# A change to a kernel

A Trainium2 kernel in raw Bass. Each change is traced through the code before it is run; then its result is given, and at the end why.

## The inputs

The reference program's inputs, by name, type and shape:

~~~text
L0_attn_a_x: float32 [8, 512, 128]
L0_attn_a_Wq: float32 [128, 128]
L0_attn_a_bq: float32 [128]
L0_attn_a_Wk: float32 [128, 128]
L0_attn_a_bk: float32 [128]
L0_attn_a_Wv: float32 [128, 128]
L0_attn_a_bv: float32 [128]
L0_attn_a_Wo: float32 [128, 128]
L0_attn_a_bo: float32 [128]
L0_attn_a_rel_emb: float32 [32, 16]
L0_attn_b_Wq: float32 [128, 128]
L0_attn_b_bq: float32 [128]
L0_attn_b_Wk: float32 [128, 128]
L0_attn_b_bk: float32 [128]
L0_attn_b_Wv: float32 [128, 128]
L0_attn_b_bv: float32 [128]
L0_attn_b_Wp: float32 [128, 128]
L0_attn_b_bp: float32 [128]
L0_ffn_gate_w: float32 [128, 8]
L0_ffn_gate_b: float32 [8]
L0_ffn_w1: float32 [8, 128, 512]
L0_ffn_b1: float32 [8, 512]
L0_ffn_w2: float32 [8, 512, 128]
L0_ffn_b2: float32 [8, 128]
L0_ffn_ws1: float32 [128, 512]
L0_ffn_bs1: float32 [512]
L0_ffn_ws2: float32 [512, 128]
L0_ffn_bs2: float32 [128]
~~~

## The kernel

This version passes the check below. Parts that the changes do not touch are left out, as marked.

~~~python
from contextlib import ExitStack
import concourse.bass as bass
from concourse import mybir
F32 = mybir.dt.float32
F32R = mybir.dt.float32r
BF16 = mybir.dt.bfloat16
F16 = mybir.dt.float16
ALU = mybir.AluOpType
ACT = mybir.ActivationFunctionType
AX = mybir.AxisListType
P = 128
NB, SEQ, D = 8, 512, 128
KB = SEQ // P
NBLK = NB * KB
H, HD = 16, 8
HH = H // 2
NGRP = H // 4
E, NE, HID = 8, 9, 512
HC = HID // P
BUCKETS, MAX_DIST = 32, 128
NV = 3 * P
EPS = 1e-5
MASK = -1e30
# ... lines 24 to 32 stand in the diff
NEAR = TILE + FAR - 1
# ... lines 34 to 39 stand in the diff
TILES = ROUTED + NB
# ... lines 41 to 46 left out
    def __init__(self, nc, ctx, prefix, clear=False):
        self.nc, self.ctx, self.prefix, self.sems = nc, ctx, prefix, [] if clear else None
# ... lines 49 to 53 left out
    def sb(self, name, shape, dt=F32):
        return self.ctx.enter_context(self.nc.sbuf_tensor(f"{self.prefix}_{name}", shape, dt))
# ... lines 56 to 64 left out
        def sb(name, shape):
            return ctx.enter_context(nc.sbuf_tensor("gate_" + name, shape, F32))
        self.given = w["gate_w"], w["gate_b"]
# ... lines 68 to 70 left out
        self.rows = nc.dram_tensor("x_rows", (NB * SEQ, D), F32, kind="Internal").ap()
        self.cols = nc.dram_tensor("x_cols", (NB, P, SEQ), F32, kind="Internal").ap()
        self.loaded = ctx.enter_context(nc.semaphore("gate_loaded"))
class Weights:
    def __init__(self, nc, ctx):
        def sb(name, shape):
            return ctx.enter_context(nc.sbuf_tensor("held_" + name, shape, F32))
        self.of = {n: sb(n, [P, D]) for n in ("wq", "wk", "wv", "wo")}
        self.bias_q, self.bias_k = sb("bias_q", [P, 1]), sb("bias_k", [P, 1])
        self.bias_v, self.bias_o = sb("bias_v", [P, D]), sb("bias_o", [P, D])
        self.loaded, self.sets = ctx.enter_context(nc.semaphore("held_loaded")), 0
    def load(self, sp, w):
        self.sets += 1
        for n in ("wq", "wk", "wv", "wo"):
            sp.dma_start(self.of[n][:], w[n]).then_inc(self.loaded, 16)
        sp.dma_start(self.bias_q[:], w["bq"].unsqueeze(1)).then_inc(self.loaded, 16)
        sp.dma_start(self.bias_k[:], w["bk"].unsqueeze(1)).then_inc(self.loaded, 16)
        sp.dma_start(self.bias_v[:], w["bv"].partition_broadcast(P)).then_inc(self.loaded, 16)
        sp.dma_start(self.bias_o[:], w["bo"].partition_broadcast(P)).then_inc(self.loaded, 16)
# ... lines 90 to 94 left out
        self.given = rel_emb, onehot
        self.rel, self.hot = tile[:, 0:H], tile[:, H:].rearrange("b (t n) -> b t n", t=2)
        self.loaded = ctx.enter_context(nc.semaphore("relative_loaded"))
    def load(self, sp):
        sp.dma_start(self.rel, self.given[0]).then_inc(self.loaded, 16)
        sp.dma_start(self.hot, self.given[1].rearrange("t b n -> b t n")).then_inc(self.loaded, 16)
def load_constants(nc, ctx, x, resid, ident, identb, half_power, loaded, gate, held, w, relative):
    c = Core(nc, ctx, "init")
    zeroed, made = c.sem("zeroed"), c.sem("made")
    block = ctx.enter_context(nc.Block())
    rows = x.rearrange("b (k p) d -> p (b k) d", p=P)
    @block.sync
# ... lines 107 to 116 stand in the diff
        nc.gpsimd.memset(ident[:], 0.0).then_inc(zeroed, 1)
        nc.gpsimd.memset(identb[:], 0.0).then_inc(zeroed, 1)
        nc.gpsimd.memset(gate.tri[:], 1.0).then_inc(zeroed, 1)
        pool.wait_ge(zeroed, 3)
        for m in (ident, identb):
            nc.gpsimd.affine_select(out=m[:], in_=m[:], compare_op=ALU.not_equal, fill=1.0, base=0,
                                    pattern=[[-1, P]], channel_multiplier=1).then_inc(made, 1)
        nc.gpsimd.affine_select(out=gate.tri[:], in_=gate.tri[:], compare_op=ALU.is_gt, fill=0.0, base=0,
                                pattern=[[1, E], [-1, E]], channel_multiplier=0).then_inc(made, 1)
class RelativeTables:
    COPIES = 16
    def __init__(self, nc, c, given, psum, identb):
        self.nc, self.identb = nc, identb
        self.input, self.scratch = given
        self.keybias = c.sb("keybias", [P, H, NEAR], BF16)
        self.stack = c.sb("stack", [P, TILE], BF16)
        self.rowbias = c.sb("rowbias", [P, H, SEQ], BF16)
        self.far = c.sb("far", [H, 1])
# ... lines 135 to 149 stand in the diff
                          [[NV - 1, self.COPIES], [self.COPIES * NV, H], [1, width]])
# ... lines 151 to 163 stand in the diff
        nc.gpsimd.memset(self.stack[3 * TILE:, :], 0.0).then_inc(self.s["spare_zeroed"], 1)
        for t in range(3):
            at = slice(TILE * t, TILE * (t + 1))
            pool.wait_ge(self.s["spare_zeroed"], 2 + t)
            nc.gpsimd.tensor_copy(self.stack[at, :], self.identb[at, at]).then_inc(self.s["spare_zeroed"], 1)
# ... lines 169 to 174 left out
    def link(self, dve, ins):
        self.done += 1
        ins.then_inc(self.s["vec_chain"], 1)
        dve.wait_ge(self.s["vec_chain"], self.done)
    def make_vectors(self, dve):
        nc, vec = self.nc, self.vec
        dve.wait_ge(self.s["vec_full"], 2)
        self.link(dve, nc.vector.tensor_copy(self.far[:], self.up[0:H, NV - 1:NV]))
        for t, bank in enumerate((self.up, self.down)):
            ins = nc.vector.tensor_scalar(vec[:, t, :], bank[0:H, 0:NV], self.far[:, 0:1], SCALE, ALU.subtract, ALU.mult)
# ... lines 185 to 193 stand in the diff
        nc.vector.tensor_copy(parts[:, 2, :], vec[:, 0, :]).then_inc(self.s["vec_ready"], 1)
    def banks_free(self, pe):
        pe.wait_ge(self.s["vec_chain"], 2)
# ... lines 197 to 203 left out
        for at in range(0, P, TILE):
# ... lines 205 to 210 left out
class CausalTables:
    def __init__(self, nc, c, identb):
        self.nc, self.identb = nc, identb
# ... lines 214 to 222 stand in the diff
        nc.gpsimd.memset(self.rowmask[:], 0.0).then_inc(self.zeroed, 1)
# ... lines 224 to 231 left out
    def add_bias(self, bank, col, h, width):
        return self.nc.tensor.matmul(bank[:, col:col + P], self.identb[:], self.keymask[:], start=False, stop=True,
# ... lines 234 to 241 stand in the diff
        qs, ks = c.sb("qs", [P, H, SEQ], BF16), c.sb("ks", [P, H, SEQ], BF16)
# ... lines 243 to 254 left out
        qkp = [c.sb(f"qkp{i}", [P, 3, SEQ], BF16) for i in range(2)]
# ... lines 256 to 273 left out
            yg = c.sb("yg", [P, YG, 2, KB, D])
        row_ps = [c.bank(f"row{i}") for i in range(3)]
        col_ps = [c.bank(f"col{i}") for i in range(3)]
# ... lines 277 to 284 stand in the diff
        s = {n: c.sem(n) for n in names}
        block = ctx.enter_context(nc.Block())
        SLOTS = [(1, "turn_ctx", 3, "old"), (2, "turn_out", 0, "old"), (3, "project", 0, "old"), (4, "turn_x", 0, "new2"),
# ... lines 288 to 293 stand in the diff
        EARLY = 4
# ... lines 295 to 314 left out
        def batch_of(b, which):
# ... lines 316 to 337 stand in the diff
                sp.dma_start(max_rows(par, half), zeros).then_inc(s[f"half{half}_loaded{par}"], 16)
            def load_max(number, par, half, stored):
                sp.wait_ge(s["m_stored"], stored)
# ... lines 341 to 352 left out
            def step(b, like, base):
                par = like % 2
                if 0 <= like < NB:
# ... lines 356 to 366 stand in the diff
                        sp.wait_ge(s["col_full"], b * (3 * H) + 3 * HH)
# ... lines 368 to 375 left out
                next_weights(b * SPLITS + 1, like, 1)
# ... lines 377 to 383 stand in the diff
                    load_half(m, par, 1)
# ... lines 385 to 392 stand in the diff
            sp.wait_ge(s["rows_stored"], 16 * NB)
# ... lines 394 to 397 left out
        def _(pool):
            def step(b, like, base):
# ... lines 400 to 403 left out
                if 0 <= like + 2 < NB:
                    m = b + 2
                    normalise(m)
# ... lines 407 to 412 stand in the diff
                        split_weights(b * SPLITS - 1)
# ... lines 414 to 417 left out
                    for part in range(2):
                        for which in range(1 if like < 0 else 2):
                            pool.wait_ge(s[f"part_{'qk'[which]}"], m * 3 + part + 1)
                            src, dst = ((qk32, rest), (rest, qk32))[part]
                            nc.gpsimd.tensor_tensor(dst[which][:], src[which][:], qkp[which][:, part],
                                                    ALU.subtract).then_inc(s[f"rest_{'qk'[which]}"], 1)
                    if like == -2:
                        gather_rows(1, 1, 2)
                        tables.zero_far(pool)
                    pool.wait_ge(s["xn_ready"], m + 1)
                    for k in range(KB):
                        ins = nc.gpsimd.tensor_tensor(resid[:, bass.ds(m * KB + k, 1), :].squeeze(1),
# ... lines 430 to 446 left out
                nc.gpsimd.tensor_scalar(var_eps[:], meanvar[:, :, 1], EPS, None, ALU.add).then_inc(s["ln_eps"], 1)
                pool.wait_ge(s["ln_eps"], m + 1)
                nc.gpsimd.tensor_tensor(rstd[:], var_eps[:], half_power[:], ALU.pow).then_inc(s["ln_rstd"], 1)
# ... lines 450 to 471 left out
                def link(ins):
                    nonlocal count
                    count += 1
                    ins.then_inc(s["rank_chain"], 1)
                    pool.wait_ge(s["rank_chain"], count)
# ... lines 477 to 506 left out
        def _(pe):
            def products(b, h):
# ... lines 509 to 511 left out
                n = b + 1
# ... lines 513 to 519 stand in the diff
                            if x == 0 and not (b == 0 and h == 0):
                                pe.wait_ge(s["exp_done"], b * (3 * H) + 3 * (h - 1) + i + 1)
# ... lines 522 to 599 left out
            def step(b, like, base):
# ... lines 601 to 608 stand in the diff
                    if h == 0 and 0 <= like - 1 < NB:
# ... lines 610 to 617 left out
        def _(act):
# ... lines 619 to 661 left out
            def round_part(b, like, base, h):
                for which, first in ((0, 6), (1, 7)):
                    part = h - first + EARLY * (like < 0)
                    if not 0 <= part < 3:
                        continue
# ... lines 667 to 676 stand in the diff
# ... lines 677 to 688 left out
            run(step)
# ... lines 690 to 695 stand in the diff
                dve.wait_ge(s["ln_stats"], m + 1)
                if m > 0:
                    dve.wait_ge(s["xn_ready"], m)
# ... lines 699 to 719 left out
            def mix(n):
                if pending is None:
                    return
                dve.wait_ge(s[f"yg{n}_full"], 16 * 2 * KB)
                for r in range(2):
                    for k in range(KB):
                        at = KB * n + k
                        ins = nc.vector.scalar_tensor_tensor(resid[:, at, :], yg[:, n % YG, r, k, :], share[:, r, at:at + 1],
                                                             resid[:, at, :], ALU.mult, ALU.add)
                    ins.then_inc(s["mixed"], 1)
                    dve.wait_ge(s["mixed"], 2 * n + r + 1)
# ... lines 731 to 744 left out
                nc.vector.tensor_scalar(mparts[:, :, 0, :], src, -1.0, None, ALU.mult).then_inc(s["m_chain"], 1)
# ... lines 746 to 749 left out
                nc.vector.tensor_copy(mparts[:, :, 1, :], max_rest[:, 0]).then_inc(s["m_chain"], 1)
                dve.wait_ge(s["m_chain"], at + 3)
                nc.vector.tensor_tensor(max_rest[:, 1], max_rest[:, 0], mparts[:, :, 1, :], ALU.subtract).then_inc(s["m_chain"], 1)
                dve.wait_ge(s["m_chain"], at + 4)
                nc.vector.tensor_copy(mparts[:, :, 2, :], max_rest[:, 1]).then_inc(s["m_split"], 1)
# ... lines 755 to 800 left out
                    nc.vector.tensor_tensor(dst[1][:], src[1][:], qkp[1][:, part], ALU.subtract).then_inc(s["rest_k"], 1)
            MIX_AT = {0: 2, 4: 3, 6: 4, 9: 5, 13: 6}
            def prepare():
                for v in vaug:
                    nc.vector.memset(v[:, :, :, HD:32], 0.0).then_inc(s["v_set"], 1)
                dve.wait_ge(s["v_set"], 2)
                for v in vaug:
                    nc.vector.memset(v[:, :, :, HD:HD + 1], 1.0).then_inc(s["v_set"], 1)
# ... lines 809 to 816 stand in the diff
                        tables.make_vectors(dve)
# ... lines 818 to 850 left out
def ffn(nc, name, resid, ident, gate, w, yrows, wsplit, share, slotu, early, out=None, held=None, ahead=None):
    with ExitStack() as ctx:
# ... lines 853 to 858 left out
        gap, ratio, wsum = (c.sb(n, [P, NBLK]) for n in ("gap", "ratio", "wsum"))
        chosen = c.sb("chosen", [P, NBLK + 1, E], BF16)
        before, ones = c.sb("before", [P, P], BF16), c.sb("ones", [P, P], BF16)
# ... lines 862 to 864 left out
        tiles_of, first_of, end_of = (c.sb(n, [P, E]) for n in ("tiles_of", "first_of", "end_of"))
        pos = c.sb("pos", [P, NBLK, E])
        slot = c.sb("slot", [P, 2 * NBLK])
# ... lines 868 to 878 stand in the diff
# ... lines 879 to 882 left out
# ... lines 883 to 899 stand in the diff
            return slice(SEQ * b, SEQ * (b + 1))
# ... lines 901 to 904 left out
        def uses_of(i, n):
            return i // n + 1
        shared_at = 0 if early else ROUTED
        routed_at = NB if early else 0
# ... lines 909 to 918 stand in the diff
        def _(sp):
            sp.dma_start(xnT[:, tokens(0)], gate.cols[0]).then_inc(s["xT0_loaded"], 16)
            sp.dma_start(shared_w1[:].bitcast(F32), wsplit[0]).then_inc(s["shared_loaded"], 16)
# ... lines 922 to 966 left out
            for par in range(2):
                sp.wait_ge(s[f"y_stored{par}"], 16 * ((ROUTED + 1 - par) // 2))
            if out is not None:
# ... lines 970 to 976 stand in the diff
        def _(pool):
# ... lines 978 to 993 left out
# ... lines 994 to 1020 stand in the diff
# ... lines 1021 to 1042 left out
                    ids(q)
# ... lines 1044 to 1051 stand in the diff
                pe.wait_ge(s["made"], 1)
# ... lines 1053 to 1061 left out
            def order(q):
# ... lines 1063 to 1065 left out
                for j in range(CHUNK * q, CHUNK * (q + 1)):
                    if q in ACT_IDS:
                        pe.wait_ge(s["id_scaled"], CHUNK * ACT_IDS.index(q) + j - CHUNK * q + 1)
                    ins = nc.tensor.matmul(order_ps, lowhot[:, j, :], highid[:, j, :], start=(j == 0),
                                           stop=(j == 2 * NBLK - 1))
# ... lines 1071 to 1081 stand in the diff
                    return shared_w1, shared_w2
# ... lines 1083 to 1240 left out
        def _(dve):
            chained = [0]
            def link(ins):
                chained[0] += 1
                ins.then_inc(s["top_chain"], 1)
                dve.wait_ge(s["top_chain"], chained[0])
# ... lines 1247 to 1286 left out
            def experts():
                link(nc.vector.tensor_tensor(end_of[:], first_of[:], tiles_of[:], ALU.add))
                link(nc.vector.tensor_tensor(shares_of[:], end_of[:].unsqueeze(1).broadcast_to([P, ROUTED, E]), tile_no[:], ALU.is_le))
# ... lines 1290 to 1300 stand in the diff
                if i >= 2:
                    dve.wait_ge(s["hid_full"], HC * (i - 1))
                nc.vector.tensor_tensor(xl[i % 2][:], whole, xh[i % 2][:].bitcast(F32), ALU.subtract).then_inc(s["xl_ready"], 1)
            def split(i, k):
                if k in act_rounds(i):
                    dve.wait_ge(s["h_high"], rounds_before(i, k, True) + 1)
                else:
                    if i >= 2:
                        dve.wait_ge(s["out_full"], i - 1)
                    dve.wait_ge(s["gelu_done"], HC * i + k + 1)
                    nc.vector.tensor_copy(hh[i % 2][:, k, :], hid[k][:]).then_inc(s["h_high_odd"], 1)
                    dve.wait_ge(s["h_high_odd"], rounds_before(i, k, False) + 1)
                nc.vector.tensor_tensor(hl[i % 2][:, k, :], hid[k][:], hh[i % 2][:, k, :].bitcast(F32),
                                        ALU.subtract).then_inc(s["h_split"], 1)
            def bring_back(i):
                dve.wait_ge(s["back_full"], i + 1)
                if is_shared(i):
                    b = i - shared_at
                    rows = resid[:, blocks(b), :].rearrange("p k d -> p (k d)")
                    nc.vector.tensor_tensor(rows, back_ps[:], rows, ALU.add).then_inc(s["shared_added"], 1)
                else:
                    j = i - routed_at
# ... lines 1323 to 1340 stand in the diff
                for k in range(HC):
# ... lines 1342 to 1357 left out
            if early:
                for i in range(5, NB):
# ... lines 1360 to 1368 stand in the diff
                    low_part(tile_low)
# ... lines 1370 to 1382 stand in the diff
        resid = ctx.enter_context(nc.sbuf_tensor("resid", [P, NBLK, D], F32))
        ident = ctx.enter_context(nc.sbuf_tensor("ident", [P, P], F32))
        identb = ctx.enter_context(nc.sbuf_tensor("identb", [P, P], BF16))
        half_power = ctx.enter_context(nc.sbuf_tensor("half_power", [P, KB], F32))
        held = Weights(nc, ctx)
        share = ctx.enter_context(nc.sbuf_tensor("share", [P, 2, NBLK], F32))
        slotu = ctx.enter_context(nc.sbuf_tensor("slotu", [P, 2 * NBLK], mybir.dt.uint32))
# ... lines 1390 to 1405 stand in the diff
        ffn(nc, "g", resid, ident, gate, f, yrows, wsplit, share, slotu, False, out)
def distance_onehot():
# ... lines 1408 to 1413 left out
    bucket = np.where(n < exact, n, np.minimum(far, BUCKETS - 1))
# ... lines 1415 to 1428 stand in the diff
    import concourse.bacc as bacc
# ... lines 1430 to 1456 left out
    edge = given("edge", edge_rows()).bitcast(BF16)
    zeros = given("zeros", np.zeros((3, HH, SEQ // 2), np.float32)).bitcast(BF16)
# ... lines 1459 to 1462 left out
~~~

## The check

Each version is built for the chip and then run in the instruction-level simulator with its race detector on. The run must end, and the outputs must be finite and agree with the reference within bounds. A version can fail by a data race, a semaphore race, a deadlock, NaN or inf, wrong values, a read of memory that it has not written, or a refusal by the build. The simulator fills memory that was never written with NaN and refuses most reads of bytes that still belong to an earlier tile. The race detector takes semaphore waits and drains, with what follows from them, as order. Queue order serves between TensorE's matmuls and transposes, except in the row-tile case below; on another engine it does not order a compute instruction's write after an earlier compute instruction's read, whatever the distance. It also counts as data races, when nothing orders them, two engines on one PSUM bank and 32-partition quadrant, reads included; two matmuls from different row tiles of one tiling mode into one bank and quadrant; and two Pool instructions in which different Q7 cores both read or both write the same 16 partitions, the cores being counted from each operand's start partition. A wait on an engine's compute instruction covers its earlier compute instructions. Most reads of SBUF or PSUM bytes last written under another tensor's name are refused, padding included.

## Change 1, to the kernel above

~~~diff
--- before.py
+++ after.py
@@ -24,9 +24,10 @@
 SCALE = float(HD) ** -0.5
 QPARTS = [0, 0, 0, 1, 1, 2]
 KPARTS = [0, 1, 2, 0, 1, 0]
-TERMS = len(QPARTS)
+TERMS, PARTS = len(QPARTS), 3
+RUNS = [[(0, 0, 1, 3), (3, 1, 1, 2), (5, 2, 1, 1)], [(5, 0, 1, 1), (3, 0, 2, 1), (0, 0, 3, 1)]]
 ROWG = P // 2
-HALF_DMAS = 3
+HALF_DMAS = 7
 MROW = TERMS * HD
 FAR = 113
 TILE = 32
@@ -34,6 +35,7 @@
 CORNER, CORNERS = MROW + 3, KB * (P // TILE - 1)
 NPB = 8
 YG = 8
+XG = 8
 SPLITS = 3
 ROUTED = (2 * NB * SEQ + E * (SEQ - 1)) // SEQ
 SLOTB = ROUTED * KB
@@ -107,10 +109,9 @@
     def _(sp):
         sp.dma_start(resid[:, 0:KB, :], rows[:, 0:KB, :]).then_inc(loaded[0], 16)
         relative.load(sp)
-        held.load(sp, w)
-        sp.dma_start(resid[:, KB:, :], rows[:, KB:, :]).then_inc(loaded[1], 16)
-        sp.dma_start(gate.w[:], gate.given[0]).then_inc(gate.loaded, 16)
-        sp.dma_start(gate.b[:], gate.given[1].partition_broadcast(P)).then_inc(gate.loaded, 16)
+    @block.scalar
+    def _(act):
+        held.load(act, w)
     @block.gpsimd
     def _(pool):
         nc.gpsimd.memset(half_power[:], -0.5)
@@ -135,15 +136,11 @@
         self.vec = c.sb("vec", [H, 2, NV])
         self.parts = c.sb("parts", [H, 4, NV], BF16)
         self.up, self.down = psum
-        names = "vec_full vec_chain vec_ready stored row_spread key_spread far_zeroed spare_zeroed"
+        names = "vec_full vec_chain vec_ready row_vec_ready stored row_stored row_spread key_spread far_zeroed spare_zeroed"
         self.s, self.done = {n: c.sem(n) for n in names.split()}, 0
-    def store(self, sp):
-        sp.wait_ge(self.s["vec_ready"], 1)
+    def store(self, sp, t, sem):
         dst = self.scratch.rearrange("t h c n -> h t c n")
-        for t in range(4):
-            sp.dma_start(dst[:, t], self.parts[:, t, :].unsqueeze(1).broadcast_to([H, self.COPIES, NV])).then_inc(
-                self.s["stored"], 16)
-        sp.wait_ge(self.s["stored"], 64)
+        sp.dma_start(dst[:, t], self.parts[:, t, :].unsqueeze(1).broadcast_to([H, self.COPIES, NV])).then_inc(self.s[sem], 16)
     def spread(self, sp, t, tile, first, count, at, width, sem):
         for a in range(count // self.COPIES):
             src = bass.AP(self.scratch.tensor, t * H * self.COPIES * NV + P - 1 - self.COPIES * a,
@@ -151,13 +148,21 @@
             into = slice(first + self.COPIES * a, first + self.COPIES * (a + 1))
             sp.dma_start(tile[into, :, at:at + width], src).then_inc(self.s[sem], 16)
     def spread_rows(self, sp):
+        sp.wait_ge(self.s["row_vec_ready"], 1)
+        self.store(sp, 3, "row_stored")
+        sp.wait_ge(self.s["row_stored"], 16)
         self.spread(sp, 3, self.rowbias, 0, P, 2 * P, 2 * P, "row_spread")
     def spread_keys(self, sp):
+        sp.wait_ge(self.s["vec_ready"], 1)
+        for t in range(3):
+            self.store(sp, t, "stored")
+        sp.wait_ge(self.s["stored"], 48)
         for t in range(3):
             self.spread(sp, t, self.keybias, TILE * t, TILE, 0, NEAR, "key_spread")
+    def zero_rows(self, pool):
+        self.nc.gpsimd.memset(self.rowbias[:, :, 0:2 * P].bitcast(F32), 0.0).then_inc(self.s["far_zeroed"], 1)
     def zero_far(self, pool):
         nc = self.nc
-        nc.gpsimd.memset(self.rowbias[:, :, 0:2 * P], 0.0).then_inc(self.s["far_zeroed"], 1)
         pool.wait_ge(self.s["far_zeroed"], 1)
         nc.gpsimd.memset(self.keybias[3 * TILE:, :, :], 0.0).then_inc(self.s["spare_zeroed"], 1)
         pool.wait_ge(self.s["spare_zeroed"], 1)
@@ -185,9 +190,9 @@
         self.link(dve, ins)
         nc.vector.memset(vec[:, 0, 0:P - 1], MASK)
         self.link(dve, nc.vector.memset(vec[:, 1, 2 * P:], MASK))
+        nc.vector.tensor_copy(self.parts[:, 3, :], vec[:, 1, :]).then_inc(self.s["row_vec_ready"], 1)
     def make_parts(self, dve):
         nc, vec, parts = self.nc, self.vec, self.parts
-        nc.vector.tensor_copy(parts[:, 3, :], vec[:, 1, :])
         for t in range(2):
             self.link(dve, nc.vector.tensor_copy(parts[:, t, :], vec[:, 0, :]))
             self.link(dve, nc.vector.tensor_tensor(vec[:, 0, :], vec[:, 0, :], parts[:, t, :], ALU.subtract))
@@ -214,9 +219,9 @@
         self.keymask = c.sb("keymask", [P, P], BF16)
         self.rowmask = c.sb("rowmask", [P, SEQ], BF16)
         self.zeroed, self.made = c.sem("mask_zeroed"), c.sem("mask_made")
-    def store(self, sp):
+    def spread_rows(self, sp):
         pass
-    spread_rows = spread_keys = look_up = make_vectors = make_parts = banks_free = store
+    spread_keys = look_up = make_vectors = make_parts = banks_free = zero_rows = spread_rows
     def zero_far(self, pool):
         nc = self.nc
         nc.gpsimd.memset(self.keymask[:], 0.0).then_inc(self.zeroed, 1)
@@ -234,8 +239,8 @@
                                      skip_group_check=True)
     def row_bias(self, h, width):
         return self.rowmask[:, SEQ - width:]
-def attention(nc, name, resid, ident, identb, half_power, gate, held, edge, relative, scratch, maxima, zeros, loaded, whole=None,
-              wsplit=None, pending=None):
+def attention(nc, name, resid, ident, identb, half_power, gate, held, edge, relative, scratch, maxima, zeros, loaded, x=None,
+              whole=None, wsplit=None, pending=None):
     with ExitStack() as ctx:
         c = Core(nc, ctx, name, clear=relative is not None)
         scale = 1.0 if relative else SCALE
@@ -277,8 +282,8 @@
         out_ps = c.bank("out")
         work = c.bank("work")
         tables = RelativeTables(nc, c, relative, row_ps[0:2], identb) if relative else CausalTables(nc, c, identb)
-        names = ("edges_loaded v_set bq_scaled ln_stats ln_mv ln_eps ln_rstd xn_ready part_q part_k rest_q rest_k "
-                 "q_written k_written half0_loaded0 half1_loaded0 half0_loaded1 half1_loaded1 row_full row_read m_chain m_split m_stored m_loaded col_full exp_done "
+        names = ("edges0_loaded edges1_loaded v_set bq_scaled ln_stats ln_mv ln_eps ln_rstd xn_ready part_q part_k rest_q rest_k "
+                 "q_written0 q_written1 q_written2 k_written0 k_written1 k_written2 half0_loaded0 half1_loaded0 half0_loaded1 half1_loaded1 row_full row_read m_chain m_split m_stored m_loaded col_full exp_done "
                  " pv_done out_read work_full work_read r_ready bias_added w_high w_split xl_ready raw_loaded raw_high raw_low halves_stored mixed "
                  "g_stats g_mv g_eps g_rstd gx_ready rows_stored cols_stored compared rank_chain ranked").split()
         names += [f"yg{b}_full" for b in range(NB)] if pending is not None else []
@@ -288,6 +293,9 @@
                  (5, "turn_max", 1, "cur"), (6, "q", 0, "new2"), (7, "k", 0, "new2"), (8, "turn_ctx", 0, "cur"),
                  (9, "turn_ctx", 1, "cur"), (10, "v", 0, "new"), (11, "turn_max", 0, "new"), (12, "gate_turn", 0, "old"), (13, "turn_ctx", 2, "cur"),
                  (14, "gate", 0, "old")]
+        def load_x(sp, n):
+            at = slice(KB * n, KB * (n + 1))
+            sp.dma_start(resid[:, at, :], x.rearrange("b (k p) d -> p (b k) d", p=P)[:, at, :]).then_inc(loaded[n], 16)
         def valid(b, which):
             n = {"old": b - 1, "cur": b, "new": b + 1, "new2": b + 2}[which]
             return 0 <= n < NB
@@ -316,22 +324,33 @@
             return b + {"old": -1, "cur": 0, "new": 1, "new2": 2}[which]
         @block.sync
         def _(sp):
-            for par in range(2):
+            def load_edges(par):
                 for which, tile in enumerate((qs, ks)):
-                    sp.dma_start(tile[ROWG * par + MROW:ROWG * (par + 1), :, :],
-                                 edge[which].unsqueeze(1).broadcast_to([ROWG - MROW, H, SEQ])).then_inc(s["edges_loaded"], 16)
+                    sp.dma_start(tile[ROWG * par + MROW:ROWG * (par + 1), :, :], edge[which]).then_inc(s[f"edges{par}_loaded"], 16)
+            load_edges(0)
+            if loaded:
+                load_x(sp, 1)
             def store_parts(m, par, which, part):
                 sp.wait_ge(s[f"part_{'qk'[which]}"], m * 3 + part + 1)
-                for t, used in enumerate((QPARTS, KPARTS)[which]):
-                    if used == part:
-                        sp.dma_start(scratch[par, which, t].rearrange("d h n -> h d n"),
-                                     qkp[which][:, part]).then_inc(s[f"{'qk'[which]}_written"], 16)
+                sp.dma_start(scratch[par, which, part].rearrange("d h n -> h d n"),
+                             qkp[which][:, part]).then_inc(s[f"{'qk'[which]}_written{part}"], 16)
+            def load_run(m, par, which, run, heads, half):
+                term, part, parts, repeats = RUNS[which][run]
+                for p in range(part, part + parts):
+                    sp.wait_ge(s[f"{'qk'[which]}_written{p}"], (m + 1) * 16)
+                dst = (qs, ks)[which][ROWG * par + HD * term:ROWG * par + HD * (term + parts * repeats), heads, :]
+                of = scratch[par, which, part:part + parts, :, heads, :]
+                if repeats > 1:
+                    of = of.broadcast_to([repeats, HD, heads.stop - heads.start, SEQ])
+                    dst = dst.rearrange("(t d) h n -> t d h n", d=HD)
+                else:
+                    of = of.rearrange("t d h n -> (t d) h n")
+                sp.dma_start(dst, of).then_inc(s[f"half{half}_loaded{par}"], 16)
             def load_half(m, par, half):
                 heads = slice(HH * half, HH * (half + 1))
-                for which, dst in enumerate((qs, ks)):
-                    sp.wait_ge(s[f"{'qk'[which]}_written"], (m + 1) * 16 * TERMS)
-                    of = scratch[par, which, :, :, heads, :].rearrange("t d h n -> (t d) (h n)")
-                    sp.dma_start(dst[ROWG * par:ROWG * par + TERMS * HD, heads, :], of).then_inc(s[f"half{half}_loaded{par}"], 16)
+                for run in range(PARTS):
+                    for which in range(2):
+                        load_run(m, par, which, run, heads, half)
             def max_rows(par, half):
                 return qs[ROWG * par + MROW:ROWG * par + MROW + 3, HH * half:HH * (half + 1), :]
             def clear_max(par, half):
@@ -356,11 +375,26 @@
                     load_max(number_of(like, base, "turn_max", 1), par, 1, b * 32 + 32)
                 next_weights(b * SPLITS, like, 0)
                 if like == -2:
-                    tables.store(sp)
                     tables.spread_rows(sp)
-                if 0 <= like + 2 < NB:
+                    for part in range(PARTS):
+                        for which in range(2):
+                            store_parts(0, par, which, part)
+                        if part > 0:
+                            for which in range(2):
+                                load_run(0, par, which, part - 1, slice(0, H), 0)
+                    for half in range(2):
+                        for which in range(2):
+                            load_run(0, par, which, PARTS - 1, slice(HH * half, HH * (half + 1)), half)
+                    load_edges(1)
+                    tables.spread_keys(sp)
+                    if loaded:
+                        for n in range(2, NB):
+                            load_x(sp, n)
+                        sp.dma_start(gate.w[:], gate.given[0]).then_inc(gate.loaded, 16)
+                        sp.dma_start(gate.b[:], gate.given[1].partition_broadcast(P)).then_inc(gate.loaded, 16)
+                elif 0 <= like + 2 < NB:
                     m = b + 2
-                    for part in range(3):
+                    for part in range(PARTS):
                         for which in range(2):
                             store_parts(m, par, which, part)
                     if like >= 0:
@@ -377,7 +411,7 @@
                 if like >= 1:
                     sp.wait_ge(s["work_read"], number_of(like, base, "gate_turn", 0) + 1)
                     sp.dma_start(gate.cols[b - 1], gxT[:]).then_inc(s["cols_stored"], 16)
-                if 0 <= like + 2 < NB:
+                if -1 <= like and like + 2 < NB:
                     if like >= 0:
                         sp.wait_ge(s["col_full"], b * (3 * H) + 3 * H)
                         clear_max(par, 1)
@@ -385,8 +419,6 @@
                 next_weights(b * SPLITS + 2, like, 2)
                 if whole is not None and like == NB - 2:
                     store_halves(2 * NE - 1)
-                if like == -2:
-                    tables.spread_keys(sp)
                 if like == -1:
                     load_max(number_of(like, base, "turn_max", 0), 1 - par, 0, 16)
             run(step)
@@ -407,6 +439,7 @@
                     if like == -2:
                         held.ready(pool)
                         nc.gpsimd.tensor_scalar(bias_qs[:], bias_q[:], scale, None, ALU.mult).then_inc(s["bq_scaled"], 1)
+                        tables.zero_rows(pool)
                     if like >= 0:
                         low_of_x(m, number_of(like, base, "turn_x", 0))
                     if whole is not None and 1 <= like:
@@ -513,7 +546,8 @@
                 if h % HH == 0 and has_cols:
                     pe.wait_ge(s["m_loaded"], b * 32 + (h // HH + 1) * 16)
                 if h % HH == 0 and has_rows:
-                    pe.wait_ge(s[f"half{h // HH}_loaded{1 - par}"], (n // 2 * HALF_DMAS + 2) * 16)
+                    runs = 2 if n % 2 == 0 and h == HH else 2 * PARTS
+                    pe.wait_ge(s[f"half{h // HH}_loaded{1 - par}"], (n // 2 * HALF_DMAS + runs) * 16)
                 for i in range(3):
                     for x, ((cblk, col, width), (rblk, rcol, rwidth)) in enumerate(zip(COLBANKS[i], ROWBANKS[i])):
                         if has_cols:
@@ -601,8 +635,9 @@
                 par = like % 2
                 if like == -1:
                     tables.banks_free(pe)
-                    pe.wait_ge(s["edges_loaded"], 64)
+                    pe.wait_ge(s["edges0_loaded"], 32)
                 if like == 0:
+                    pe.wait_ge(s["edges1_loaded"], 32)
                     tables.keys_ready(pe)
                 for h in range(H):
                     products(b, h)
@@ -667,10 +702,10 @@
                     m = b + 2
                     if part == 0:
                         act.wait_ge(s["work_read"], number_of(like, base, "qk"[which], 0) + 1)
-                        if not (isinstance(m, int) and m == 0):
-                            act.wait_ge(s[f"{'qk'[which]}_written"], m * 16 * TERMS)
                     else:
                         act.wait_ge(s[f"rest_{'qk'[which]}"], m * 2 + part)
+                    if m > 0:
+                        act.wait_ge(s[f"{'qk'[which]}_written{part}"], m * 16)
                     src = (qk32[which], rest[which], qk32[which])[part]
                     nc.scalar.copy(qkp[which][:, part], src[:]).then_inc(s[f"part_{'qk'[which]}"], 1)
             def step(b, like, base):
@@ -690,6 +725,8 @@
         @block.vector
         def _(dve):
             def norm_stats(m):
+                if loaded:
+                    dve.wait_ge(loaded[m], 16)
                 for k in range(KB):
                     ins = nc.vector.bn_stats(stats[:, k, :], resid[:, bass.ds(m * KB + k, 1), :].squeeze(1))
                 ins.then_inc(s["ln_stats"], 1)
@@ -809,8 +846,6 @@
             def step(b, like, base):
                 par = like % 2
                 if like < 0:
-                    if loaded:
-                        dve.wait_ge(loaded[like + 2], 16)
                     mix(like + 2)
                     norm_stats(b + 2)
                     if like == -2:
@@ -868,11 +903,13 @@
         sloti, highi, lowi = (c.sb(n, [P, 2 * NBLK], mybir.dt.int32) for n in ("sloti", "highi", "lowi"))
         high, low = c.sb("high", [P, 2 * NBLK]), c.sb("low", [P, 2 * NBLK])
         expert, experti = c.sb("expert", [P, ROUTED]), c.sb("experti", [P, ROUTED], mybir.dt.int32)
-        lowhot = c.sb("lowhot", [P, 2 * NBLK, P], F16)
-        highhot = c.sb("highhot", [P, 2 * NBLK, SLOTB], F16)
-        highid = c.sb("highid", [P, 2 * NBLK, SLOTB], F16)
+        room = c.sb("room", [P, NBLK * (P + 2 * SLOTB)])
+        at_high, at_id = NBLK * P, NBLK * (P + SLOTB)
+        lowhot = room[:, 0:at_high].bitcast(F16).rearrange("p (n l) -> p n l", l=P)
+        highhot = room[:, at_high:at_id].bitcast(F16).rearrange("p (n h) -> p n h", h=SLOTB)
+        highid = room[:, at_id:].bitcast(F16).rearrange("p (n h) -> p n h", h=SLOTB)
         index = c.sb("index", [P, SLOTB], mybir.dt.uint32)
-        xg = [c.sb(f"xg{i}", [P, KB, D]) for i in range(3)]
+        xg = [c.sb(f"xg{i}", [P, KB, D]) for i in range(XG)]
         xh, xl = ([c.sb(f"{n}{i}", [P, SEQ], F32R) for i in range(2)] for n in ("xh", "xl"))
         w1 = [c.sb(f"w1_{i}", [P, 2, HID], F32R) for i in range(2)]
         w2 = [c.sb(f"w2_{i}", [P, 2, HC, D], F32R) for i in range(2)]
@@ -883,17 +920,21 @@
         hh, hl = ([c.sb(f"{n}{i}", [P, HC, SEQ], F32R) for i in range(2)] for n in ("hh", "hl"))
         outT = [c.sb(f"outT{i}", [P, SEQ]) for i in range(2)]
         yrow = [c.sb(f"yrow{i}", [P, KB, D]) for i in range(2)]
-        yg = [c.sb(f"yg{i}", [P, 2, KB, D]) for i in range(3)] if out is not None else None
+        yg = room[:, 0:2 * NBLK * D].rearrange("p (b r k d) -> p b r k d", b=NB, r=2, k=KB)
+        ordered, lower, upper = c.sb("ordered", [P, 2, NBLK]), c.sb("lower", [P, NBLK]), c.sb("upper", [P, NBLK])
+        first_share, part = c.sb("first_share", [P, 2, NBLK]), c.sb("part", [P, 2, 2, NBLK])
+        stored, storedi = c.sb("stored", [P, 2, 2]), c.sb("storedi", [P, 2, 2], mybir.dt.int32)
         hid_ps = [c.bank(f"hid{i}") for i in range(HC)]
         out_ps, turn_ps, back_ps, route_ps = c.bank("out"), c.bank("turn"), c.bank("back"), c.bank("route")
         rank_ps = route_ps[:, 0:(NBLK + 1) * E]
         order_ps = route_ps[:, (NBLK + 1) * E:(NBLK + 1) * E + SLOTB]
         names = ("zeroed made want_set top_chain gap_ready ratio_ready chosen_ready rank_full expert_ready "
-                 "low_ready high_ready id_made id_scaled order_full index_ready slots_ready shared_loaded xg0_full xg1_full xg2_full "
+                 "low_ready high_ready id_made id_scaled order_full index_ready slots_ready shared_loaded "
                  "w1_0_full w1_1_full w2_0_full w2_1_full bias0_full bias1_full bias2_full xg_turned xh_ready xl_ready "
                  "hid_full gelu_done h_high h_high_odd h_split out_full outT_ready back_full yrow_ready y_stored0 y_stored1 shared_added "
-                 "yg0_full yg1_full yg2_full mixed").split() + (["out_stored"] if out is not None else [])
-        names += [f"xT{b}_loaded" for b in range(NB)]
+                 "mixed rows_awaited").split() + (["out_stored"] if out is not None else [])
+        names += [f"xT{b}_loaded" for b in range(NB)] + [f"xg{i}_full" for i in range(XG)]
+        names += [f"{which}_full{b}" for which in ("low_rows", "high_rows") for b in range(NB)] if out is not None else []
         s = {n: c.sem(n) for n in names}
         block = ctx.enter_context(nc.Block())
         def tokens(b):
@@ -909,10 +950,15 @@
         def is_shared(i):
             return shared_at <= i < shared_at + NB
         def act_rounds(i):
-            return (0, 1, 2, 3) if early and is_shared(i) else (0, 2)
+            return ((0, 1, 2, 3) if early else (0, 1, 2)) if is_shared(i) else (0, 2)
         def rounds_before(i, k, own):
             mine = lambda n: [x for x in range(HC) if (x in act_rounds(n)) == own]
             return sum(len(mine(n)) for n in range(i)) + len([x for x in mine(i) if x < k])
+        MIXES = {2: [(0, 0), (1, 0)], 3: [(2, 0), (3, 0)], 4: [(4, 0), (5, 0)], 5: [(6, 0), (7, 0), (0, 1)],
+                 6: [(1, 1), (2, 1)], 7: [(3, 1), (4, 1)], 8: [(5, 1), (6, 1), (7, 1)]}
+        MIX_ORDER = [m for at in sorted(MIXES) for m in MIXES[at]]
+        def mixes_at(i):
+            return MIXES.get(i - ROUTED, [])
         CHUNK = NBLK // 2
         POOL_IDS, ACT_IDS = (0, 2), (1, 3)
         @block.sync
@@ -970,7 +1016,7 @@
                 rows = out.rearrange("b (k p) d -> p (b k) d", p=P)
                 for b in range(NB):
                     sp.wait_ge(s["shared_added"], b + 1)
-                    sp.wait_ge(s["mixed"], 2 * b + 2)
+                    sp.wait_ge(s["mixed"], MIX_ORDER.index((b, 1)) + 1)
                     sp.dma_start(rows[:, blocks(b), :], resid[:, blocks(b), :]).then_inc(s["out_stored"], 16)
                 sp.wait_ge(s["out_stored"], 16 * NB)
         @block.gpsimd
@@ -994,27 +1040,27 @@
             def gather_x(i):
                 if i == 0:
                     pool.wait_ge(s["index_ready"], 1)
-                if i >= 3:
-                    pool.wait_ge(s["xg_turned"], i - 2)
+                if i >= XG:
+                    pool.wait_ge(s["xg_turned"], i - XG + 1)
                 for k in range(KB):
                     n = KB * i + k
                     nc.gpsimd.indirect_dma_start(
-                        out=xg[i % 3][:, k, :], out_offset=None, in_=gate.rows,
-                        in_offset=bass.IndirectOffsetOnAxis(ap=index[:, n:n + 1], axis=0)).then_inc(s[f"xg{i % 3}_full"], 16)
-            def gather_y(b):
+                        out=xg[i % XG][:, k, :], out_offset=None, in_=gate.rows,
+                        in_offset=bass.IndirectOffsetOnAxis(ap=index[:, n:n + 1], axis=0)).then_inc(s[f"xg{i % XG}_full"], 16)
+            def gather_y(b, r):
                 if b == 0:
                     for par in range(2):
-                        pool.wait_ge(s[f"y_stored{par}"], 16 * ((ROUTED + 1 - par) // 2))
-                    pool.wait_ge(s["slots_ready"], 1)
-                if b >= 3:
-                    pool.wait_ge(s["mixed"], 2 * (b - 2))
-                    pool.wait_ge(s[f"yg{b % 3}_full"], 16 * 2 * KB * (b // 3))
-                for r in range(2):
-                    for k in range(KB):
-                        n = r * NBLK + KB * b + k
-                        nc.gpsimd.indirect_dma_start(
-                            out=yg[b % 3][:, r, k, :], out_offset=None, in_=yrows,
-                            in_offset=bass.IndirectOffsetOnAxis(ap=slotu[:, n:n + 1], axis=0)).then_inc(s[f"yg{b % 3}_full"], 16)
+                        least = SEQ * NB // SEQ // 2 if r == 0 else SEQ * NB // SEQ
+                        tiles = pool.value_load(storedi[0:1, r, par:par + 1], min_val=16 * least,
+                                                max_val=16 * ((ROUTED + 1) // 2))
+                        pool.wait_ge(s[f"y_stored{par}"], tiles)
+                        pool.sem_inc(s["rows_awaited"], 1)
+                for k in range(KB):
+                    n = r * NBLK + KB * b + k
+                    nc.gpsimd.indirect_dma_start(
+                        out=yg[:, b, r, k, :], out_offset=None, in_=yrows,
+                        in_offset=bass.IndirectOffsetOnAxis(ap=slotu[:, n:n + 1], axis=0)).then_inc(
+                        s[f"{('low', 'high')[r]}_rows_full{b}"], 16)
             def low_of_shared(b):
                 pool.wait_ge(s["xh_ready"], b + 1)
                 nc.gpsimd.tensor_tensor(xl[b % 2][:], xnT[:, tokens(b)], xh[b % 2][:].bitcast(F32),
@@ -1044,8 +1090,10 @@
             for j in range(2 if early else 0, ROUTED):
                 gather_x(j)
             if out is not None:
-                for b in range(NB):
-                    gather_y(b)
+                pool.wait_ge(s["slots_ready"], 1)
+                for r in range(2):
+                    for b in range(NB):
+                        gather_y(b, r)
         @block.tensor
         def _(pe):
             def ranks():
@@ -1071,11 +1119,11 @@
                 if q == 3:
                     ins.then_inc(s["order_full"], 1)
             def turn_gathered(j):
-                pe.wait_ge(s[f"xg{j % 3}_full"], 16 * KB * uses_of(j, 3))
+                pe.wait_ge(s[f"xg{j % XG}_full"], 16 * KB * uses_of(j, XG))
                 if j > 0:
                     pe.wait_ge(s["xl_ready"], routed_at + j)
                 for k in range(KB):
-                    ins = nc.tensor.transpose(turn_ps[:, P * k:P * (k + 1)], xg[j % 3][:, k, :], ident[:])
+                    ins = nc.tensor.transpose(turn_ps[:, P * k:P * (k + 1)], xg[j % XG][:, k, :], ident[:])
                 ins.then_inc(s["xg_turned"], 1)
             def weights(i):
                 if is_shared(i):
@@ -1290,11 +1338,25 @@
                 link(nc.vector.tensor_reduce(expert[:], shares_of[:], AX.X, ALU.add))
                 link(nc.vector.tensor_scalar(expert[:], expert[:], float(E - 1), 1.0, ALU.min, ALU.add))
                 nc.vector.tensor_copy(experti[:], expert[:]).then_inc(s["expert_ready"], 1)
+            def tiles_stored():
+                link(nc.vector.tensor_scalar(stored[:, :, 0], end_of[:, E - 2:E], 1.0, None, ALU.add))
+                link(nc.vector.tensor_copy(stored[:, :, 1], end_of[:, E - 2:E]))
+                link(nc.vector.tensor_copy(storedi[:], stored[:]))
+                link(nc.vector.tensor_scalar(storedi[:], storedi[:], 1, None, ALU.logical_shift_right))
+                link(nc.vector.tensor_scalar(storedi[:], storedi[:], 4, None, ALU.logical_shift_left))
             def shares():
                 dve.wait_ge(s["ratio_ready"], 2)
                 link(nc.vector.tensor_scalar(wsum[:], ratio[:], 1.0, None, ALU.add))
-                link(nc.vector.reciprocal(share[:, 0], wsum[:]))
-                link(nc.vector.tensor_tensor(share[:, 1], ratio[:], share[:, 0], ALU.mult))
+                link(nc.vector.reciprocal(first_share[:, 0], wsum[:]))
+                link(nc.vector.tensor_tensor(first_share[:, 1], ratio[:], first_share[:, 0], ALU.mult))
+                both = slot[:].rearrange("p (r n) -> p r n", r=2)
+                nc.vector.tensor_tensor(lower[:], both[:, 0], both[:, 1], ALU.is_lt)
+                link(nc.vector.tensor_tensor(upper[:], both[:, 0], both[:, 1], ALU.is_ge))
+                for r, mine in enumerate((lower, upper)):
+                    nc.vector.tensor_tensor(part[:, r, 0], first_share[:, 0], mine[:], ALU.mult)
+                    ins = nc.vector.tensor_tensor(part[:, r, 1], first_share[:, 1], (upper, lower)[r][:], ALU.mult)
+                link(ins)
+                link(nc.vector.tensor_tensor(share[:], part[:, :, 0], part[:, :, 1], ALU.add))
             def low_part(i):
                 dve.wait_ge(s["xh_ready"], i + 1)
                 whole = xnT[:, tokens(i - shared_at)] if is_shared(i) else turn_ps[:]
@@ -1323,18 +1385,23 @@
                     if j >= 2:
                         dve.wait_ge(s[f"y_stored{j % 2}"], 16 * (j // 2))
                     nc.vector.tensor_copy(yrow[j % 2][:].rearrange("p k d -> p (k d)"), back_ps[:]).then_inc(s["yrow_ready"], 1)
-            def mix(b):
-                dve.wait_ge(s["shared_added"], b + 1)
-                dve.wait_ge(s[f"yg{b % 3}_full"], 16 * 2 * KB * uses_of(b, 3))
-                for r in range(2):
-                    for k in range(KB):
-                        n = KB * b + k
-                        ins = nc.vector.scalar_tensor_tensor(resid[:, n, :], yg[b % 3][:, r, k, :], share[:, r, n:n + 1],
-                                                             resid[:, n, :], ALU.mult, ALU.add)
-                    ins.then_inc(s["mixed"], 1)
-                    dve.wait_ge(s["mixed"], 2 * b + r + 1)
+            mixes = [0]
+            def mix(b, r, added):
+                if added:
+                    dve.wait_ge(s["shared_added"], b + 1)
+                dve.wait_ge(s[f"{('low', 'high')[r]}_rows_full{b}"], 16 * KB)
+                for k in range(KB):
+                    n = KB * b + k
+                    ins = nc.vector.scalar_tensor_tensor(resid[:, n, :], yg[:, b, r, k, :], share[:, r, n:n + 1],
+                                                         resid[:, n, :], ALU.mult, ALU.add)
+                ins.then_inc(s["mixed"], 1)
+                mixes[0] += 1
+                dve.wait_ge(s["mixed"], mixes[0])
             def index_made():
-                nc.vector.tensor_copy(slotu[:], slot[:]).then_inc(s["slots_ready"], 1)
+                both = slot[:].rearrange("p (r n) -> p r n", r=2)
+                nc.vector.tensor_tensor(ordered[:, 0], both[:, 0], both[:, 1], ALU.min)
+                link(nc.vector.tensor_tensor(ordered[:, 1], both[:, 0], both[:, 1], ALU.max))
+                nc.vector.tensor_copy(slotu[:].rearrange("p (r n) -> p r n", r=2), ordered[:]).then_inc(s["slots_ready"], 1)
                 dve.wait_ge(s["order_full"], 1)
                 nc.vector.tensor_scalar(index[:], order_ps, float(MID), None, ALU.add).then_inc(s["index_ready"], 1)
             def tile(i):
@@ -1360,9 +1427,10 @@
                     tile(i)
                 bring_back(NB - 2)
                 bring_back(NB - 1)
+            if out is not None:
+                tiles_stored()
             shares()
             low_part(routed_at)
-            MIXES = {ROUTED + 4 + b: b for b in range(4)} if out is not None else {}
             for i in range(routed_at, TILES):
                 tile_low = i + 1 if i > routed_at else None
                 if tile_low is not None and tile_low < TILES:
@@ -1370,13 +1438,14 @@
                 tile(i)
                 if i == routed_at:
                     low_part(i + 1)
-                if i in MIXES:
-                    mix(MIXES[i])
+                if out is not None:
+                    for b, r in mixes_at(i):
+                        mix(b, r, i >= ROUTED + b + 2)
             bring_back(TILES - 2)
             bring_back(TILES - 1)
             if out is not None:
-                for b in range(len(MIXES), NB):
-                    mix(b)
+                for b, r in mixes_at(TILES):
+                    mix(b, r, True)
 def hybrid(nc, x, a, m, f, rel_emb, onehot, edge, zeros, out):
     nc.disable_value_cache = True
     with ExitStack() as ctx:
@@ -1390,16 +1459,16 @@
         gate = Gate(nc, ctx, f)
         yrows = nc.dram_tensor("y_rows", (ROUTED * SEQ, D), F32, kind="Internal").ap()
         wsplit = nc.dram_tensor("w_halves", (2 * NE, P, 2, HID), F32, kind="Internal").ap()
-        scratch = nc.dram_tensor("qk_parts", (2, 2, TERMS, HD, H, SEQ), BF16, kind="Internal").ap()
+        scratch = nc.dram_tensor("qk_parts", (2, 2, PARTS, HD, H, SEQ), BF16, kind="Internal").ap()
         maxima = nc.dram_tensor("maxima", (2, 3 * HH, SEQ), BF16, kind="Internal").ap()
         vectors = nc.dram_tensor("bias_vectors", (4, H, 16, NV), BF16, kind="Internal").ap()
-        loaded = [ctx.enter_context(nc.semaphore(n)) for n in ("first_loaded", "rest_loaded")]
+        loaded = [ctx.enter_context(nc.semaphore(n)) for n in [f"x{b}_loaded" for b in range(NB)]]
         with ExitStack() as outer:
             relative = RelativeInput(nc, outer, rel_emb, onehot)
             with ExitStack() as first:
                 load_constants(nc, first, x, resid, ident, identb, half_power, loaded, gate, held, a, relative)
             attention(nc, "a", resid, ident, identb, half_power, gate, held, edge[0], (relative, vectors), scratch, maxima, zeros,
-                      loaded, f["whole"], wsplit)
+                      loaded, x, f["whole"], wsplit)
         ffn(nc, "f", resid, ident, gate, f, yrows, wsplit, share, slotu, True, held=held, ahead=m)
         attention(nc, "m", resid, ident, identb, half_power, gate, held, edge[1], None, scratch, maxima, zeros, None,
                   pending=(yrows, slotu, share))
@@ -1415,14 +1484,14 @@
     return (bucket[:, None, :] == np.arange(BUCKETS)[None, :, None]).astype(np.float32)
 def edge_rows():
     import numpy as np
-    rows = np.zeros((2, 2, ROWG - MROW, SEQ), np.float32)
+    rows = np.zeros((2, 2, ROWG - MROW, H, SEQ), np.float32)
     rows[:, 1, 0:3] = 1.0
-    corner = rows[0, :, CORNER - MROW:CORNER - MROW + CORNERS].reshape(2, KB, P // TILE - 1, KB, P // TILE, TILE)
+    corner = np.zeros((2, KB, P // TILE - 1, KB, P // TILE, TILE), np.float32)
     for j in range(KB):
         for t in range(1, P // TILE):
             corner[0, j, t - 1, j, t - 1] = MASK
             corner[1, j, t - 1, j, t:] = 1.0
-    rows[0, :, CORNER - MROW:CORNER - MROW + CORNERS] = corner.reshape(2, CORNERS, SEQ)
+    rows[0, :, CORNER - MROW:CORNER - MROW + CORNERS] = corner.reshape(2, CORNERS, 1, SEQ)
     return (rows.view(np.uint32) >> 16).astype(np.uint16).view(np.float32)
 def kernel(**inputs):
     import numpy as np
~~~

### Trace

1. Hunks in order.
 - Constants: `RUNS`, `PARTS`, `HALF_DMAS = 7`, `XG = 8`.
 - `load_constants`: held weights go to the ACT queue; the later rows of `x` and the gate loads leave.
 - `RelativeTables`: `row_vec_ready`, `row_stored`, per-table `store`, `zero_rows`. `CausalTables` gets matching stubs.
 - Attention: `edges0/1_loaded`, `{q,k}_written{part}`, `load_x`, `load_run`, SP order at `like == -2`, PE and ACT waits, `norm_stats` wait.
 - ffn: `room` under `lowhot/highhot/highid/yg`, eight `xg`, `storedi`, dynamic `y_stored` waits, ordered slots, `MIXES`, `act_rounds`.
 - Host: `scratch` with 3 parts, eight `x{b}_loaded`, `edge_rows` with an H axis.

2. Do the runs rebuild the 48 rows? Q: (0,0,1,3) gives terms 0-2 part 0, (3,1,1,2) terms 3-4 part 1, (5,2,1,1) term 5 part 2, which is `QPARTS`. K: term 5 part 0, terms 3-4 parts 0,1, terms 0-2 parts 0,1,2, which is `KPARTS`. At `like == -2`, trip `part` = 1 issues run 0 (part 0) and trip 2 issues run 1 (parts 0,1); run 2 follows. Each is preceded by a wait on `written{p}` >= 16.

3. Half counts. Parity 0, m=0: half0 gets 4 full-head runs plus 2, so 6; half1 gets 2. PE for n=0 waits 96, then at h=8 `runs = 2`, so 32; the other four runs covering heads 8-15 were met at h=0. m=2 adds `clear_max` plus 6: half0 13 against 7+6, half1 9 against 7+2. Parity 1: n=1 has 6 with no clear, n=3 has 13. n=6 gives 21+6=27 and 21+2=23. All agree.

4. Repeated runs: `dst.rearrange("(t d) h n -> t d h n", d=HD)` splits partitions into two dims. The Trainium skill (DMA) warns that a non-leading SBUF dim stepping partitions mis-addresses. Is it harmful here? Steps are 8 rows times 3 and 1 row times 8, one unbroken run of 24 partitions, so the two dims fold into one leading dim in the same order, unlike the transposed example. Whether the builder folds them is not printed. The kept `store_parts` already pairs a 2-D `qkp[which][:, part]` ([128,512]) with a 3-D [16,8,512] DRAM pattern, so the builder does reconcile differing dims of the two sides. The addresses named are right; a small risk stays.

5. ACT reuse of `qkp` part: `if m > 0` waits `written{part}` >= 16m, exactly the stores of m-1. Scratch reuse: m=2 rewrites parity 0 after `part_q`, which follows the "q" slot at head 6 of step 0; PE had passed both half waits for n=0 in step -1. Ordered.

6. Edges. `edge[which]` is [16,H,SEQ], matching rows 48-63; corners occupy 3..14. PE waits `edges0` at like -1 and `edges1` at like 0, before n=1 rows. The max loads into those rows follow `m_stored`, hence PE work after those waits, so DMA write after DMA write is ordered.

7. `x` and tables. `load_x(1)` is issued before the steps, 2-7 in step -2. `norm_stats(m)` waits `loaded[m]`; could step -1 starve? It needs only x1. Does SP block for ever on `vec_ready`? DVE raises it in its own step -2, which needs only x0 of the `x` loads and no gate load, so that wait needs nothing SP now delays. `loaded[m]` needs an integer m; the loop driver is left out, while `if m > 0` on the same index is in the unchanged code. Pool writes `resid` only after `xn_ready`.

8. `row_vec_ready` is raised by the copy of `vec[:, 1, :]` after the linked memset; `store(sp, 3)` waits it, and `row_stored` 16 precedes the spread. Keys wait 48 for three stores. `zero_rows` writes columns 0-255 of `rowbias`, the DMA 256-511; the F32 view has even length. `far_zeroed` still reaches 1 before `zero_far`.

9. `held.load(act, w)`: ACT may issue plain DMAs by the Trainium skill's DMA page, and the increments stay 8 x 16.

10. `room`: 32*(128+184)=9984 floats; `lowhot` 4096, the two others 2944 each; `yg` needs 8192. Who still reads `lowhot` when `yg` is gathered? PE's order matmuls; Pool passed `index_ready`, raised after DVE's `order_full`, which also covers the id scaling. All are views of one tensor, so the name agrees. Space in g: -12288 for old `yg`, +10240 for `xg`, about +1.3 KiB small tiles, a net fall; f previously lacked `yg` and lands about where g does.

11. `gather_x(i)` waits `xg_turned` >= i-7, the turn of i-8; PE waits 64*(j//8+1). i=8 waits 1, i=22 waits 15. Right.

12. `storedi` is read by `value_load`. The printed wait is `slots_ready`, yet `index_made` must run before `tiles_stored` (gathers feed `low_part(0)`). So is the read unordered? Pool first passes `gather_x(22)`: `xg_turned` >= 15, turn 14 waits `xl_ready` >= 14, raised by DVE's `low_part(13)`, after the linked `tiles_stored`. Ordered through PE.

13. Values: `end_of` in tiles; ((end+1)>>1)<<4 for even tiles and (end>>1)<<4 for odd. A lower slot lies in expert 6 or below, so `end_of[6]` bounds r=0 and is at least 8 tiles (4 each); `end_of[7]` is at least 16 (8 each); maximum is 12*16. The bounds hold. Stores on one parity are serialized by DVE's `y_stored` wait, so the count means which tiles landed. The rows actually gathered are complete. Stores of later tiles may be in flight while `in_=yrows` names the whole tensor; no byte of theirs is fetched, so only a detector counting the whole pattern would object.

14. Shares: r=0 is first_share0 where slot0<slot1, else first_share1; r=1 the reverse; `ordered` is min, max. They match, for attention "m" as well. Each group of them ends in a `link`.

15. Mixes: `MIX_ORDER` has 16 entries. At i=25 (1,0) skips `shared_added`; the later `bring_back(24)` reads `resid` after DVE's own `mixed` wait. Every (b,1) runs with `added` true, the last at i=31 after both bring-backs. SP waits the right `mixed` index and `shared_added`. At i=25 all 23 routed rows have been brought back, so gathers can finish.

16. `act_rounds` (0,1,2) for late shared tiles feeds `rounds_before` on both sides; DVE's round 3 waits its own count. ACT's lines are left out.

17. Nothing printed leads to a failure. The riskiest new access is the low-row gather from `yrows` while later tiles are still stored; `pool.wait_ge(s[f"y_stored{par}"], tiles)` closes it for the rows it touches. The split partition view in `load_run` comes next. The forecast is a pass, with those two as the reserve.

Verdict before the run: it passes the check (chance of passing: 69 in 100).

### Result

The version was refused by the build.

~~~text
AssertionError: Cannot rearrange SBTensorHandle or PSumTensorHandle across different partitions
  line 424, in _: run(step)
  line 312, in run: step(b, b, first_use[b])
  line 384, in step: load_run(0, par, which, part - 1, slice(0, H), 0)
  line 345, in load_run: dst = dst.rearrange("(t d) h n -> t d h n", d=HD)
~~~

## Trying a fix

Step 4 named this line. At `like == -2` the first `load_run`, q run `(0, 0, 1, 3)`, has `repeats` 3, so `dst.rearrange` splits 24 partitions and is refused. The repair leaves `dst` whole against the broadcast source, covering `(3, 1, 1, 2)` too and keeping every count.

~~~diff
--- before.py
+++ after.py
@@ -343,5 +343,4 @@
                 if repeats > 1:
                     of = of.broadcast_to([repeats, HD, heads.stop - heads.start, SEQ])
-                    dst = dst.rearrange("(t d) h n -> t d h n", d=HD)
                 else:
                     of = of.rearrange("t d h n -> (t d) h n")
~~~

`dst` stays [24 or 16, heads, SEQ] and the source [3 or 2, HD, heads, SEQ], with equal element counts in the same order. The passing kernel already paired [48, 8, 512] with [48, 4096], and [128, 512] with [16, 8, 512], so differing dims are accepted. A source with a zero-step leading dim against merged partitions is new. Semaphore totals do not move. Faults behind the refusal, such as the dynamic wait or the gather from `yrows`, remain the larger doubt. Chance of passing: 72 in 100.

The patched version failed with a data race.

~~~text
RaceCondition: Serialization hazard (Pool instruction with Q7 core 6 writing SBUF partitions 96-111 then Pool instruction with Q7 core 0 writing SBUF partitions 96-111): the earlier instruction is Pool instruction #19 and engine Pool is only synchronized with Pool instructions through #18 when the current instruction issues; two Q7 cores both reading, or both writing, the same 16 SBUF partitions at the same time can corrupt data and hang the Pool engine (seen on trn2 hardware). Make the Pool engine wait for the earlier instruction's completion before it issues the current one.
Earlier instruction:
I-632 :  PL TensorTensor wait:S[a_part_q]>=2 out=[dt.float32@a_qk32_0_set:[[512, 128], [1, 512]]] in=[dt.float32@a_rest0_set:[[512, 128], [1, 512]], dt.bfloat16@a_qkp0_set+512:[[1536, 128], [1, 512]]] op=AluOpType.subtract  update:S[a_rest_q]++1
Current instruction:
[cut]
~~~

### A second try, on top of the first

The build refusal is gone; a race it hid now shows. Pool #19, the subtraction after `a_part_q` >= 2, writes `qk32` over 128 partitions, core 6 on 96-111. The current instruction is cut; likely it is the memset of `self.keybias[3 * TILE:, :, :]`, where core 0 writes 96-111. It waits on `far_zeroed` >= 1. That increment came from the rowbias memset just before it, after the subtractions, so the wait covered them. The change moved the memset into `zero_rows`, ahead of them, and the wait now covers nothing later. A repair must make Pool wait for its last subtraction, keeping the early memset. At m = 0 the two parts leave `rest_q` at 2. The wait belongs before `zero_far`; the later `stack` accesses still wait on `spare_zeroed`.

~~~diff
--- before.py
+++ after.py
@@ -456,4 +456,5 @@
                     if like == -2:
                         gather_rows(1, 1, 2)
+                        pool.wait_ge(s["rest_q"], m * 2 + 2)
                         tables.zero_far(pool)
                     pool.wait_ge(s["xn_ready"], m + 1)
~~~

Pool's own two increments of `rest_q` at m = 0 satisfy the wait, and ACT's `part_q` already lets both subtractions run, so no deadlock arises. The next increment needs ACT's part for m = 1, whose subtraction Pool issues after this wait, so the semaphore stays ordered. In attention "m" the wait is harmless. What remains open lies further on: `value_load` into the `y_stored` waits, the gather from `yrows`, and `room` with its two float views. Chance of passing: 73 in 100.

The patched version passed the check.

The pass bears out both causes and shows that the builder pairs the whole `dst` with the broadcast source. It does not show which instruction the cut line named, since the new wait stands before everything in `zero_far`; that it was the `keybias` memset is inferred from the code. The patched version was not run on a chip. Both edits cure their faults and keep the change. The second gives up overlap between Pool's last subtraction and the `zero_far` memsets. The kept `far_zeroed` wait is now redundant there, since `zero_rows` precedes that subtraction.

## Why change 1 failed

The build's rule comes from the message: a slice of a raw SBUF tensor (an `SBTensorHandle`) cannot be rearranged across partitions, even where the result would name the same rows. Before the change, `load_half` rearranged only the DRAM side.

The second rule is the check's: two Pool instructions in which different Q7 cores both read or both write the same 16 partitions need a completion wait or an explicit drain between them, since queue order does not hold one core back for another. The cores are counted from the operand's start partition. The Trainium skill's GPSIMD page likewise says that consecutive Pool instructions are no barrier between cores. The old wait in `zero_far` gave that order only because its memset followed the subtractions.

On a chip. The build refuses this version, so no program exists and nothing reaches a chip.

The trace in hindsight. Step 4 quoted the deciding line and asked the right question, but weighed mainly whether the addresses would be correct. It left the builder's acceptance as a small risk. The refusal comes when the view is made, before the `dma_start` below it is called.

The printed code gave a warning: the split was applied to the SBUF side. The Trainium skill's DMA page advises blocking on the DRAM side or with separate DMAs.

The support taken from `store_parts` was weak, because there the SBUF operand keeps its partition dim whole and only the DRAM pattern is rearranged. The reconciling of differing dims argued that the split was unnecessary, as the patched version shows. Step 17 ranked this place second, behind the `yrows` gather.

Step 8 asked only whether `far_zeroed` still reaches 1. It did not ask which Pool instructions the wait still covered after `zero_rows` moved. That was the second fault, kept out of sight by the refusal. Step 17's statement that nothing printed leads to a failure was therefore false: the subtractions, the moved memset and the wait in `zero_far` are all printed.

To carry over. When a change in raw Bass rearranges an SBUF tensor for a DMA, check whether the pattern splits the partition dim: the builder refuses that on such a handle even where the partitions form one contiguous run. Keep the SBUF side's partition dim whole and express the repetition on the DRAM side. When an instruction that raises a semaphore moves earlier, list what the waits on it used to cover as well, and not only whether the count is still reached.
